# A change to a kernel

A Trainium2 kernel in raw Bass. Each change is traced through the code before it is run; then its result is given, and at the end why.

## The inputs

From the reference program:

~~~python
kernel_name = 'mk_gps_d2_gnn_r16_65ac3d'
~~~

The reference program's inputs, by name, type and shape:

~~~text
x: float32 [1250, 768]
src: int32 [21250]
dst: int32 [21250]
L0_gnn_W1: float32 [768, 768]
L0_gnn_a_src1: float32 [4, 192]
L0_gnn_a_dst1: float32 [4, 192]
L0_gnn_b1: float32 [768]
L0_gnn_W2: float32 [768, 768]
L0_gnn_a_src2: float32 [4, 192]
L0_gnn_a_dst2: float32 [4, 192]
L0_gnn_b2: float32 [768]
L0_mix_qkv_w: float32 [2304, 768]
L0_mix_qkv_b: float32 [2304]
L0_mix_proj_w: float32 [768, 768]
L0_mix_proj_b: float32 [768]
L0_mix_rf: float32 [256, 96]
L0_ffn_router_w: float32 [4, 768]
L0_ffn_router_b: float32 [4]
L0_ffn_w1: float32 [4, 768, 1536]
L0_ffn_b1: float32 [4, 1536]
L0_ffn_w2: float32 [4, 1536, 768]
L0_ffn_b2: float32 [4, 768]
L0_ffn_ln_g: float32 [768]
L0_ffn_ln_b: float32 [768]
L1_gnn_W1: float32 [768, 768]
L1_gnn_att_src1: float32 [768]
L1_gnn_att_dst1: float32 [768]
L1_gnn_b1: float32 [768]
L1_gnn_W2: float32 [768, 768]
L1_gnn_att_src2: float32 [768]
L1_gnn_att_dst2: float32 [768]
L1_gnn_b2: float32 [768]
L1_mix_Wq: float32 [768, 768]
L1_mix_bq: float32 [768]
L1_mix_Wk: float32 [768, 768]
L1_mix_bk: float32 [768]
L1_mix_Wv: float32 [768, 768]
L1_mix_bv: float32 [768]
L1_mix_Wo: float32 [768, 768]
L1_mix_bo: float32 [768]
L1_ffn_router_w: float32 [8, 768]
L1_ffn_w1: float32 [8, 128, 768]
L1_ffn_w2: float32 [8, 768, 128]
~~~

## The kernel

This version passes the check below. Parts that the changes do not touch are left out, as marked.

~~~python
import concourse.bass as bass
from concourse import mybir
from contextlib import ExitStack
F32 = mybir.dt.float32
BF16 = mybir.dt.bfloat16
U16 = mybir.dt.uint16
I32 = mybir.dt.int32
U32 = mybir.dt.uint32
ALU = mybir.AluOpType
ACT = mybir.ActivationFunctionType
AX = mybir.AxisListType.X
N, D = 1250, 768
T, NT = 125, 10
# ... lines 14 to 18 left out
CH = [(0, 500), (500, 500), (1000, 250)]
TG = [(0, 4), (4, 4), (8, 2)]
HALF = D // 2
# ... lines 22 to 25 left out
H0, C0 = 4, 192
MH, MD, RF = 8, 96, 256
# ... lines 28 to 30 left out
def front(layer):
# ... lines 32 to 34 left out
    for t in range(NT):
# ... lines 36 to 38 left out
        if layer == 1:
            seq += {7: [("rows", 0), ("step", 0)], 8: [("step", 1)], 9: [("step", 2)]}.get(t, [])
        if layer > 1:
            seq += {3: [("rows", 0)], 5: [("step", 0)], 7: [("step", 1)]}.get(t, [])
    if layer == 0:
        seq.append(("rows", 0))
    return seq
def plan():
    V, A = [], []
    def turned(stage, groups=range(3)):
        A.extend(("tr", stage, g, k) for g in groups for k in range(KD))
    def gat(layer):
        heads = H0 if layer < 2 else 1
        V.append(("sc", layer))
        def rows(h):
            A.extend(("p", layer, h, i, q) for i in range(2) for q in range(3))
        for what, i in front(layer):
            if what == "h":
                A.extend(("h", layer, i, half) for half in range(2))
            elif what == "asrow":
                A.extend(("asrow", layer, i, q) for q in range(3))
            elif what == "rows":
                rows(i)
        if heads > 1:
            for h in range(heads - 1):
                rows(h + 1)
            V.extend(("acc", layer, h, b) for h in range(heads) for b in range(5))
        else:
            V.extend(("acc", layer, g, i) for g in range(5) for i in range(4))
    turned("ln0")
# ... lines 69 to 73 left out
                if keys:
                    V.append(keys.pop(0))
    V.extend(keys)
    def qk(h):
        V.extend((x, h, c) for x in "qk" for c in range(3))
# ... lines 79 to 84 stand in the diff
        if h + 1 < MH:
            qk(h + 1)
        V.extend(("num", h, i) for i in range(2))
    turned("mix0")
    for t in range(NT):
        V.extend(("proj", t, half) for half in range(2))
        V.extend(("mask", t, g) for g in range(3))
    gat(0)
    turned("gat0")
    gat(1)
    turned("lnf")
    V.append(("logits",))
    for u in range(11):
        if u < 10:
# ... lines 99 to 107 stand in the diff
    V.extend(("kv1", i) for i in range(2))
    V.extend(("n1", t, i) for t in range(NT) for i in range(2))
    turned("mix1")
    V.extend(("proj1", t, half) for t in range(NT) for half in range(2))
    gat(2)
    turned("gat1")
    gat(3)
    turned("lng", (0, 1))
    A.extend(("g1", 0, i) for i in range(4))
    turned("lng", (2,))
    V.append(("router",))
    A.extend(("g1", 1, i) for i in range(4))
    V.append(("imp",))
    for c in range(6):
        if 1 < c < 5:
            A.extend(("g1", c, i) for i in range(4))
        if c < 5:
            V.extend(("gb", c, i) for i in range(4))
        if c > 0:
            V.extend(("g2", c - 1, i) for i in range(4))
    return V, A
def gps_kernel(nc, w, out):
    V_LIST, A_LIST = plan()
    V_AT = {name: i for i, name in enumerate(V_LIST)}
    A_AT = {name: i for i, name in enumerate(A_LIST)}
# ... lines 133 to 138 left out
    with ctx:
        def sem(name):
            return ctx.enter_context(nc.semaphore(name))
# ... lines 142 to 157 left out
        XT_AT, B_AT, C_AT, D_AT = 0, 7500, 15260, 22940
# ... lines 159 to 162 left out
        XT = mem(XT_AT, KD, N)
        Y = mem(C_AT, NT, D)
# ... lines 165 to 167 left out
        ROW = [mem(ROW_AT + i * D, D) for i in range(6)]
# ... lines 169 to 184 left out
        ASC, ADC, AS2, MX, EM, P1C, P2C = (small(H0, NT) for _ in range(7))
# ... lines 186 to 208 left out
        STATS4 = ROW[5][:, 0:NT * H0 * 6].rearrange("p (a b c) -> p a b c", a=NT, b=H0)
        V0 = mem(B_AT, NT, MH, MD + 1)
        AT = mem(B_AT, KD, N)
        QK_AT = F_AT
        QKW = [mem(QK_AT + i * 1152, 2, KD, MD) for i in range(2)]
        QT, KT, Q2, K2 = (mem(QK_AT + 2304 + i * N, N) for i in range(4))
# ... lines 215 to 226 left out
        RFT = in_d(RF)
# ... lines 228 to 230 left out
        HALVES = in_d(128)
# ... lines 232 to 250 left out
        WA_PART = [[mem(F_AT + at + i * n, n) for i in range(2)]
                   for at, n in ((12500, C0), (12500, C0), (9216, D), (10000, D))]
# ... lines 253 to 290 left out
        v_filled, a_filled = sem("v_filled"), sem("a_filled")
        v_drained, a_drained = sem("v_drained"), sem("a_drained")
        x_loaded, edges_loaded = [sem(f"x_loaded{i}") for i in range(5)], sem("edges_loaded")
        consts_made, zeros_made, zeros_written = sem("consts_made"), sem("zeros_made"), sem("zeros_written")
        stats_made, std_made, scale_made = sem("stats_made"), sem("std_made"), sem("scale_made")
        tile_normed, x_normed = sem("tile_normed"), sem("x_normed")
        pair_stats, pair_std, pair_normed = sem("pair_stats_made"), sem("pair_std_made"), sem("pair_normed")
# ... lines 298 to 304 left out
        slot_done = sem("residual_done")
        count_loaded = [sem("counts_loaded0"), sem("counts_loaded1")]
        count_summed = sem("counts_summed")
        mask_saved = sem("mask_saved")
# ... lines 309 to 314 stand in the diff
        as_made, p_made, h_ones = sem("source_scores_made"), sem("target_scores_made"), sem("h_ones_made")
        gatb_loaded = sem("gat1_bias_loaded")
        row_made, score_made = sem("slope_rows_made"), sem("scores_made")
        exp_made, et_made, et_used = sem("exp_made"), sem("weights_made"), sem("weights_used")
# ... lines 319 to 329 left out
        m1_small = sem("mix1_constants_loaded")
        te_made, te_used, kvb_zero = sem("phi_parts_made"), sem("phi_made"), sem("kv1_cleared")
        gw1_loaded, gw2_loaded, grw_loaded = sem("gw1_loaded"), sem("gw2_loaded"), sem("grouter_loaded")
        rl_made, re_made, rp_made, gates_made, ga_made = (sem("router_centred"), sem("router_exp"), sem("router_probs"),
                                                          sem("gates_made"), sem("gated_hidden"))
        dve_step, act_step, pool_step = sem("dve_step"), sem("act_step"), sem("pool_step")
        block = ctx.enter_context(nc.Block())
        NCONST = 15
        @block.tensor
        def _(pe):
            count = {"V": 0, "A": 0}
            def fill(ring, name):
                at, banks, drained = (V_AT, BANKS_V, v_drained) if ring == "V" else (A_AT, BANKS_A, a_drained)
                i = at[name]
                assert i == count[ring], (name, i, count[ring])
                count[ring] += 1
                if i >= len(banks):
                    pe.wait_ge(drained, i - len(banks) + 1)
                return banks[i % len(banks)]
            def mm(o, lhsT, rhs, start, stop, share=False):
                return pe.matmul(o, lhsT, rhs, start=start, stop=stop, skip_group_check=share)
            def turn(stage, source, ready, groups=range(3)):
                for g in groups:
                    t0, n = TG[g]
                    for k in range(KD):
                        ready(t0 + n - 1)
                        b = fill("A", ("tr", stage, g, k))
                        for i in range(n):
                            last = pe.transpose(b[:, i * T:(i + 1) * T], source[0:T, t0 + i, k * 128:(k + 1) * 128],
                                                IDENT[0:T, 0:T])
                        last.then_inc(a_filled, 1)
            def turned(stage, g=2):
                pe.wait_ge(a_drained, A_AT[("tr", stage, g, KD - 1)] + 1)
            def natural_product(ring, name, weight, n, xt, blocks=KD, n0=0, tile=0):
                b = fill(ring, name)
                for k in range(blocks):
                    last = mm(b[0:T, 0:n], xt[:, k, tile * T:(tile + 1) * T], weight[:, k, n0:n0 + n],
                              k == 0, k == blocks - 1)
                last.then_inc(v_filled if ring == "V" else a_filled, 1)
            pe.wait_ge(consts_made, NCONST)
            turn("ln0", Y, lambda t: pe.wait_ge(x_normed, t + 1))
            keys = list(range(NKEY))
            def key_rows():
                i = keys.pop(0)
                pe.wait_ge(keys_made, 1)
                b = fill("V", ("key", i))
# ... lines 376 to 380 left out
            turned("ln0")
            pe.wait_ge(wv_loaded, 16)
            for t in range(NT):
                for half in range(2):
                    natural_product("V", ("v", t, half), W, HALF, XT, n0=half * HALF, tile=t)
# ... lines 386 to 390 left out
            def qk(h):
                pe.wait_ge(qkw_loaded[h % 2], 16 * (h // 2 + 1))
                for i, x in enumerate("qk"):
                    for c, (n0, n) in enumerate(CH):
                        b = fill("V", (x, h, c))
                        for k in range(KD):
                            last = mm(b[0:MD, 0:n], QKW[h % 2][:, i, k, :], XT[:, k, n0:n0 + n], k == 0, k == KD - 1)
# ... lines 398 to 409 stand in the diff
                    for j in range(2):
# ... lines 411 to 421 stand in the diff
                b = fill("V", ("kv", h))
                for m in range(2):
                    for t in range(NT):
                        last = mm(b[:, m * 97:(m + 1) * 97], PK[0:T, t, m * 128:(m + 1) * 128], V0[0:T, t, h, :],
# ... lines 426 to 429 left out
                pe.wait_ge(a_drained, A_AT[("pq", h, 1, 2)] + 1)
                pe.wait_ge(v_drained, V_AT[("kv", h)] + 1)
                for i in range(2):
                    b = fill("V", ("num", h, i))
                    for j in range(5):
                        t = 5 * i + j
                        for m in range(2):
                            last = mm(b[0:T, j * 97:(j + 1) * 97], PQ[:, m, t * T:(t + 1) * T], KV0[:, m, :],
# ... lines 438 to 440 left out
            turn("mix0", Y, lambda t: None)
            turned("mix0")
            pe.wait_ge(wp_loaded, 16)
            for j in range(NT):
                for half in range(2):
                    natural_product("V", ("proj", j, half), W, HALF, AT, n0=half * HALF, tile=j)
                pe.wait_ge(count_summed, j + 1)
                for g, (t0, n) in enumerate(TG):
                    b = fill("V", ("mask", j, g))
# ... lines 450 to 453 left out
            def column_rows(name, col):
                for q, (t0, n) in enumerate(TG):
                    b = fill("A", name + (q,))
                    for i in range(n):
                        last = pe.transpose(b[:, i * T:(i + 1) * T], col[0:T, t0 + i:t0 + i + 1].to_broadcast([T, 128]),
                                            IDENT[0:T, 0:T])
                    last.then_inc(a_filled, 1)
            def gat_front(layer):
                heads = H0 if layer < 2 else 1
                weight = WG0 if layer == 0 else W
                pe.wait_ge(wa_made, layer + 1)
                b = fill("V", ("sc", layer))
                for t in range(NT):
                    for k in range(KD):
                        last = mm(b[0:T, t * 2 * heads:(t + 1) * 2 * heads], XT[:, k, t * T:(t + 1) * T],
# ... lines 469 to 471 left out
                for what, i in front(layer):
                    if what == "asrow":
                        pe.wait_ge(as_made, layer + 1)
                        column_rows(("asrow", layer, i), ASC[:, i, :])
                    elif what == "h":
                        for half in range(2):
                            natural_product("A", ("h", layer, i, half), weight, HALF, XT, n0=half * HALF, tile=i)
                    elif what == "rows":
                        pe.wait_ge(p_made, layer + 1)
                        rows(layer, i)
            def gat4(layer):
                gat_front(layer)
                pe.wait_ge(a_drained, A_AT[("h", layer, NT - 1, 1)] + 1)
                for h in range(H0):
                    banks = [None] * 5
                    for j in range(NT):
                        n = (layer * H0 + h) * NT + j
                        pe.wait_ge(et_made, n + 1)
                        for t in range(NT):
                            if j == 0 and t % 2 == 0:
                                banks[t // 2] = fill("V", ("acc", layer, h, t // 2))
                            o = banks[t // 2][0:T, (t % 2) * (C0 + 1):(t % 2 + 1) * (C0 + 1)]
                            last = mm(o, ET4[n % 4][0:T, t * T:(t + 1) * T], HN4[0:T, j, h, :],
                                      j == 0 and t % 2 == 0, j == NT - 1, share=True)
                            if j == NT - 1 and t % 2 == 1:
# ... lines 497 to 507 stand in the diff
                for g in range(5):
                    pe.wait_ge(et_made, 80 + (layer - 2) * 5 + g + 1)
                    for tt in range(2):
                        for p in range(2):
                            b = fill("V", ("acc", layer, g, 2 * tt + p))
                            n = HALF + p
                            for j in range(NT):
                                last = mm(b[0:T, 0:n], ET1[g % 2][0:T, j, tt * T:(tt + 1) * T],
# ... lines 516 to 518 left out
            pe.wait_ge(v_drained, V_AT[("acc", 0, H0 - 1, 4)] + 1)
            turn("gat0", Y, lambda t: None)
            turned("gat0")
            gat4(1)
            turn("lnf", Y, lambda t: pe.wait_ge(tile_normed, t + 1))
            pe.wait_ge(pooled, 1)
            pe.wait_ge(rw_loaded, 32)
            b = fill("V", ("logits",))
            for k in range(KD):
                last = mm(b[:, 0:4], POOLC[:, k:k + 1].to_broadcast([128, 128]), RW0[:, k, :], k == 0, k == KD - 1)
            last.then_inc(v_filled, 1)
            for u in range(11):
                if u < 10:
                    e, c = divmod(u, 5)
                    for i in range(6):
                        if c == 0:
                            pe.wait_ge(f1_first[i] if e == 0 else f1_loaded[e], 16)
                        b = fill("A", ("f1", u, i))
                        for j in range(2):
                            m = 2 * i + j
                            for k in range(KD):
                                last = mm(b[:, j * 250:(j + 1) * 250], W1[:, k, m * 128:(m + 1) * 128],
                                          XT[:, k, c * 250:(c + 1) * 250], k == 0, k == KD - 1)
                        last.then_inc(a_filled, 1)
                if u > 0:
# ... lines 544 to 546 left out
                    for i in range(4):
                        tt, half = divmod(i, 2)
                        b = fill("V", ("f2", u - 1, i))
                        for m in range(HM):
                            last = mm(b[0:T, 0:HALF], HB[(u - 1) % 2][:, m, tt * T:(tt + 1) * T],
                                      W2[:, m, half * HALF:(half + 1) * HALF], m == 0, m == HM - 1)
                        last.then_inc(v_filled, 1)
            def q1(c):
                n0, n = CH[c]
                for m in range(KD):
                    b = fill("A", ("q1", m, c))
# ... lines 558 to 568 stand in the diff
            pe.wait_ge(m1w[1], 16)
            for t in range(NT):
                for half in range(2):
                    natural_product("V", ("k1", t, half), WF[1], HALF, XT, n0=half * HALF, tile=t)
            pe.wait_ge(m1w[2], 16)
            for t in range(NT):
                for half in range(2):
                    natural_product("V", ("v1", t, half), WF[0], HALF, XT, n0=half * HALF, tile=t)
# ... lines 577 to 579 left out
            for i in range(2):
                b = fill("V", ("kv1", i))
                for j in range(3):
                    m = 3 * i + j
                    for t in range(NT):
                        last = mm(b[:, j * 129:(j + 1) * 129], K1[0:T, t, m * 128:(m + 1) * 128], V1[0:T, t, m, :],
# ... lines 586 to 588 left out
            for t in range(NT):
                for i in range(2):
                    b = fill("V", ("n1", t, i))
                    for j in range(3):
                        m = 3 * i + j
                        last = mm(b[0:T, j * 130:(j + 1) * 130], QT1[:, m, t * T:(t + 1) * T], KVB[:, m, :], True, True)
                    last.then_inc(v_filled, 1)
            pe.wait_ge(v_drained, V_AT[("n1", NT - 1, 1)] + 1)
            turn("mix1", K1, lambda t: None)
            turned("mix1")
            pe.wait_ge(m1w[3], 16)
            for t in range(NT):
                for half in range(2):
                    natural_product("V", ("proj1", t, half), WF[1], HALF, AT, n0=half * HALF, tile=t)
            gat1(2)
            pe.wait_ge(v_drained, V_AT[("acc", 2, 4, 3)] + 1)
            turn("gat1", Y, lambda t: None)
            turned("gat1")
            gat1(3)
            def up1(c):
                pe.wait_ge(gw1_loaded, 16)
                for i in range(4):
                    b = fill("A", ("g1", c, i))
                    for j in range(2):
                        e = 2 * i + j
                        for k in range(KD):
                            last = mm(b[:, j * 250:(j + 1) * 250], GW1[:, k, e * I1:(e + 1) * I1],
                                      XT[:, k, c * 250:(c + 1) * 250], k == 0, k == KD - 1)
                    last.then_inc(a_filled, 1)
            turn("lng", Y, lambda t: pe.wait_ge(tile_normed, 10 + t + 1), (0, 1))
            turned("lng", 0)
            up1(0)
            turn("lng", Y, lambda t: pe.wait_ge(tile_normed, 10 + t + 1), (2,))
            turned("lng")
            pe.wait_ge(grw_loaded, 16)
            b = fill("V", ("router",))
            for t in range(NT):
                for k in range(KD):
                    last = mm(b[0:T, t * E1:(t + 1) * E1], XT[:, k, t * T:(t + 1) * T], RWT[:, k, :], k == 0, k == KD - 1)
# ... lines 628 to 634 left out
            for c in range(6):
# ... lines 636 to 647 left out
                if c > 0:
                    pe.wait_ge(v_drained, V_AT[("gb", c - 1, 3)] + 1)
                    pe.wait_ge(gw2_loaded, 16)
                    for i in range(4):
                        tt, half = divmod(i, 2)
                        b = fill("V", ("g2", c - 1, i))
                        for e in range(E1):
                            last = mm(b[0:T, 0:HALF], GA[(c - 1) % 2][:, e, tt * T:(tt + 1) * T],
                                      GW2[:, e, half * HALF:(half + 1) * HALF], e == 0, e == E1 - 1)
                        last.then_inc(v_filled, 1)
            assert count == {"V": len(V_LIST), "A": len(A_LIST)}
        @block.scalar
        def _(act):
            count = [0]
            own = [0]
            def bank(name):
                i = A_AT[name]
                assert i == count[0], (name, i, count[0])
                count[0] += 1
                return BANKS_A[i % ABANKS]
            def turn(stage, into, bias=None, groups=range(3)):
                for g in groups:
                    t0, n = TG[g]
                    for k in range(KD):
                        act.wait_ge(a_filled, A_AT[("tr", stage, g, k)] + 1)
                        b = bank(("tr", stage, g, k))
                        o, i = into[:, k, t0 * T:(t0 + n) * T], b[:, 0:n * T]
                        if bias is None:
                            act.activation(o, i, ACT.Copy).then_inc(a_drained, 1)
                        else:
                            act.activation(o, i, ACT.Relu, bias=bias[:, k:k + 1]).then_inc(a_drained, 1)
# ... lines 679 to 682 left out
            def normalise(stage, g):
                t0, n = TG[g]
                act.wait_ge(scale_made, 3 * (stage - 1) + g + 1)
                for t in range(t0, t0 + n):
                    if t % 2 == 0:
                        act.wait_ge(y_stored[t // 2], 16 * stage)
                    act.activation(Y[0:T, t, :], Y[0:T, t, :], ACT.Identity, scale=RSTD[0:T, t:t + 1],
                                   bias=NMR[0:T, t:t + 1]).then_inc(tile_normed, 1)
            def pair_deviation(i):
                act.wait_ge(pair_stats, i + 1)
                s = slice(2 * (i // 2), 2 * (i // 2) + 2)
                act.activation(STD[0:T, s], VAR[0:T, s], ACT.Sqrt).then_inc(pair_std, 1)
            for g in range(3):
                deviation(0, g)
            turn("ln0", XT)
            def squares(h):
                for i, x in enumerate("qk"):
                    for c, (n0, n) in enumerate(CH):
                        act.wait_ge(v_drained, V_AT[(x, h, c)] + 1)
                        src, dst = ((QT, Q2), (KT, K2))[i]
                        act.activation(dst[0:MD, n0:n0 + n], src[0:MD, n0:n0 + n], ACT.Square).then_inc(squares_made, 1)
            squares(0)
            for h in range(MH):
# ... lines 706 to 712 stand in the diff
                    for j in range(2):
                        t = 2 * i + j
                        last = act.activation(PK[0:T, t, :], b[0:T, j * RF:(j + 1) * RF], ACT.Exp, bias=KN[0:T, t:t + 1])
                    last.then_inc(a_drained, 1)
                for m in range(2):
                    for c, (n0, n) in enumerate(CH):
                        act.wait_ge(a_filled, A_AT[("pq", h, m, c)] + 1)
                        b = bank(("pq", h, m, c))
                        act.activation(PQ[:, m, n0:n0 + n], b[:, 0:n], ACT.Exp).then_inc(a_drained, 1)
# ... lines 722 to 729 stand in the diff
                        act.activation(PROW[h % 2][i][:, t0 * T:(t0 + n) * T], b[:, 0:n * T],
                                       ACT.Copy).then_inc(a_drained, 1)
            def weigh(et):
                act.activation(et, et, ACT.Relu, scale=-1.0).then_inc(act_step, 1)
# ... lines 734 to 736 left out
            def step4(layer, i):
                n = layer * H0 * NT + i
                if i < H0 * NT:
                    h, j = divmod(i, NT)
                    act.wait_ge(a_drained, A_AT[("p", layer, h, 1, 2)] + 1)
                    if n >= 2:
                        act.wait_ge(score_made, n - 1)
                    act.activation(E24[n % 2][0:T, :], PROW[h % 2][1][0:T, :], ACT.Identity,
                                   bias=AS2[0:T, h, j:j + 1]).then_inc(row_made, 1)
# ... lines 746 to 753 stand in the diff
                act.wait_ge(score_made, n)
                if i < 5:
                    for j in range(NT):
                        last = act.activation(E21[0:T, j, :], PROW[0][1][0:T, i * 250:(i + 1) * 250], ACT.Identity,
# ... lines 758 to 761 left out
            def gat(layer):
                heads = H0 if layer < 2 else 1
                step = step4 if layer < 2 else step1
# ... lines 765 to 769 left out
                for what, i in front(layer):
                    if what == "h":
                        for half in range(2):
                            act.wait_ge(a_filled, A_AT[("h", layer, i, half)] + 1)
                            b = bank(("h", layer, i, half))
                            if heads > 1:
                                o = HN4[0:T, i, 2 * half:2 * half + 2, 0:C0]
# ... lines 777 to 779 left out
                            act.activation(o, v, ACT.Copy).then_inc(a_drained, 1)
                    elif what == "asrow":
                        if i > 1:
                            act.wait_ge(max_done, layer * H0 + i - 1)
                        for q, (t0, n) in enumerate(TG):
                            act.wait_ge(a_filled, A_AT[("asrow", layer, i, q)] + 1)
                            b = bank(("asrow", layer, i, q))
                            act.activation(ASROW[i % 2][:, t0 * T:(t0 + n) * T], b[:, 0:n * T],
                                           ACT.Copy).then_inc(a_drained, 1)
                    elif what == "rows":
                        rows(layer, i)
                    else:
                        step(layer, i)
                        done = i + 1
                for i in range(done, H0 * NT + 1 if layer < 2 else 6):
                    step(layer, i)
# ... lines 796 to 803 left out
            turn("gat0", XT, BC[0])
# ... lines 805 to 808 left out
            turn("lnf", XT, groups=(0,))
            deviation(1, 2)
            normalise(1, 2)
            turn("lnf", XT, groups=(1, 2))
            act.wait_ge(routed, 1)
            act.activation(GATE[:, 1:2], LV[:, 1:2], ACT.Exp).then_inc(gate_exp, 1)
            for u in range(10):
# ... lines 816 to 820 left out
                for i in range(6):
                    act.wait_ge(a_filled, A_AT[("f1", u, i)] + 1)
                    b = bank(("f1", u, i))
# ... lines 824 to 827 left out
                    last.then_inc(a_drained, 1)
                    if i > 0:
                        expo(i - 1)
                expo(5)
                act.wait_ge(t_made, u + 1)
                act.activation(EB, HB[u % 2], ACT.Gelu).then_inc(gelu_made, 1)
                if u >= 7:
# ... lines 835 to 843 stand in the diff
            act.wait_ge(act_step, own[0])
# ... lines 845 to 852 stand in the diff
                        act.wait_ge(te_used, n_te - 1)
                    e = TE[n_te % 2][:, 0:n]
                    act.activation(e, b[:, 0:n], ACT.Relu, scale=-1.0, bias=NBQ1[:, m:m + 1]).then_inc(act_step, 1)
                    own[0] += 1
                    act.activation(TR[n_te % 2][:, 0:n], b[:, 0:n], ACT.Relu, bias=BQ1[:, m:m + 1]).then_inc(a_drained, 1)
# ... lines 858 to 870 left out
            turn("mix1", AT)
            gat(2)
            act.wait_ge(grow_loaded[2], 48)
            turn("gat1", XT, BC[1])
            gat(3)
            turn("lng", XT, groups=(0,))
            deviation(2, 2)
            normalise(2, 2)
            turn("lng", XT, groups=(1,))
            def up1(c):
                for i in range(4):
                    act.wait_ge(a_filled, A_AT[("g1", c, i)] + 1)
                    b = bank(("g1", c, i))
                    act.activation(GA[c % 2][:, 2 * i:2 * i + 2, :], b[:, 0:500].rearrange("p (a b) -> p a b", a=2),
                                           ACT.Silu).then_inc(a_drained, 1)
            up1(0)
            turn("lng", XT, groups=(2,))
# ... lines 888 to 891 left out
            assert count[0] == len(A_LIST)
        @block.vector
        def _(dve):
            count = [0]
            own = [0]
            def bank(name):
                i = V_AT[name]
                assert i == count[0], (name, i, count[0])
                count[0] += 1
                return BANKS_V[i % VBANKS]
            def step(ins):
                ins.then_inc(dve_step, 1)
                own[0] += 1
                return own[0]
# ... lines 906 to 908 left out
            def now(ins):
                after(step(ins))
            def stats(t, src):
                s = STATS[0:T, t % 2]
                for i in range(2):
                    n = step(dve.bn_stats(s[:, i, :], src[:, i * HALF:(i + 1) * HALF]))
                after(n)
                return step(dve.bn_aggr(MV[0:T, t, :], s.rearrange("p a b -> p (a b)")))
# ... lines 917 to 919 left out
            def scale(stage, g):
                t0, n = TG[g]
                dve.wait_ge(std_made, 3 * stage + g + 1)
                s = slice(t0, t0 + n)
                now(dve.reciprocal(RSTD[0:T, s], STD[0:T, s]))
                dve.scalar_tensor_tensor(NMR[0:T, s], MV[0:T, s, 0], -1.0, RSTD[0:T, s], ALU.mult,
# ... lines 926 to 931 stand in the diff
                now(dve.reciprocal(RSTD[0:T, t0:t0 + n], STD[0:T, t0:t0 + n]))
                for t in range(t0, t0 + n):
                    normalise(Y[0:T, t, :], Y[0:T, t, :], t).then_inc(x_normed, 1)
            for t in range(NT):
                if t % 2 == 0:
                    dve.wait_ge(x_loaded[t // 2], 16)
                stats(t, Y[0:T, t, :])
# ... lines 939 to 944 left out
            dve.wait_ge(consts_made, NCONST)
            step(dve.tensor_copy(SRCF[0:T], SRCI[0:T]))
            step(dve.tensor_copy(TRASH[0:T], TRASHI[0:T]))
# ... lines 948 to 953 left out
            def key_group():
                i = keys.pop(0)
                dve.wait_ge(v_filled, V_AT[("key", i)] + 1)
                b = bank(("key", i))
                for j in range(min(KEYG, EC - i * KEYG)):
# ... lines 959 to 961 left out
                    step(dve.tensor_scalar(EQ[c % 2][0:T], row, KEY[0:T, c:c + 1], 0.0, ALU.is_equal, ALU.add,
                                           accum_out=COUNT[0:T, c:c + 1]))
                    ins = dve.scalar_tensor_tensor(EQL[c % 2][0:T], row, KEY[0:T, c:c + 1], LOWER[0:T], ALU.is_equal,
                                                   ALU.mult, accum_out=SEEN[0:T, c:c + 1])
                    if j < KEYG - 1 and c < EC - 1:
                        scratch[c % 2] = step(ins)
# ... lines 968 to 971 left out
                if i % 5 == 4 or i == NKEY - 1:
# ... lines 973 to 975 left out
                    step(dve.tensor_scalar(s(FIRSTF), s(SEEN), 1.0, None, ALU.min))
# ... lines 977 to 981 left out
            for t in range(NT):
                for half in range(2):
                    dve.wait_ge(v_filled, V_AT[("v", t, half)] + 1)
                    b = bank(("v", t, half))
                    dve.tensor_tensor(V0[0:T, t, 4 * half:4 * half + 4, 0:MD],
# ... lines 987 to 994 left out
            def qk(h):
                for i, x in enumerate("qk"):
                    for c, (n0, n) in enumerate(CH):
                        dve.wait_ge(v_filled, V_AT[(x, h, c)] + 1)
                        b = bank((x, h, c))
                        dve.tensor_scalar((QT, KT)[i][0:MD, n0:n0 + n], b[0:MD, 0:n], QKB[0:MD, i, h:h + 1],
                                                  float(MD) ** -0.5, ALU.add, ALU.mult).then_inc(v_drained, 1)
            qk(0)
            for h in range(MH):
# ... lines 1004 to 1008 left out
                for i in range(2):
# ... lines 1010 to 1015 left out
                    dve.tensor_tensor(Y[0:T, 5 * i:5 * i + 5, h * MD:(h + 1) * MD], v[:, :, 0:MD],
                                              r.unsqueeze(2).to_broadcast([T, 5, MD]), ALU.mult).then_inc(v_drained, 1)
# ... lines 1018 to 1023 left out
            def score_weights(layer, blocks):
# ... lines 1025 to 1030 left out
                for k in blocks:
                    for h in range(heads):
                        for i, row in enumerate((a_s, a_d)):
                            cols = slice(h * width, (h + 1) * width)
# ... lines 1035 to 1042 left out
            def project(name, slots, bias, between, before=lambda t: None):
                for t in range(NT):
# ... lines 1045 to 1052 left out
                    dve.wait_ge(v_drained, count[0])
# ... lines 1054 to 1078 left out
            def gat_front(layer):
                heads = H0 if layer < 2 else 1
                hs = slice(0, heads)
                dve.wait_ge(v_filled, V_AT[("sc", layer)] + 1)
                b = bank(("sc", layer))
                v = b[0:T, 0:2 * heads * NT].rearrange("p (t a h) -> p a h t", t=NT, a=2)
                step(dve.tensor_copy(ADC[0:T, hs], v[:, 1]))
                dve.tensor_copy(ASC[0:T, hs], v[:, 0]).then_inc(v_drained, 1)
                dve.wait_ge(v_drained, count[0])
                dve.tensor_scalar(AS2[0:T, hs], ASC[0:T, hs], SLOPE, None, ALU.mult).then_inc(as_made, 1)
                n = 0
                for h in range(heads):
                    dve.wait_ge(a_drained, A_AT[("asrow", layer, h, 2)] + 1)
                    for t in range(NT):
# ... lines 1093 to 1097 left out
                        if t < NT - 1:
                            tok[n % 2] = step(ins)
# ... lines 1100 to 1108 left out
                now(dve.tensor_tensor(P1C[0:T, hs], ADC[0:T, hs], EM[0:T, hs], ALU.subtract))
                dve.scalar_tensor_tensor(P2C[0:T, hs], ADC[0:T, hs], SLOPE, EM[0:T, hs], ALU.mult,
                                         ALU.subtract).then_inc(p_made, 1)
            heads_done = [0]
            def gat4(layer):
                gat_front(layer)
                dve.wait_ge(mask_saved, 32)
                def drain_head(h):
                    for k in range(5):
                        dve.wait_ge(v_filled, V_AT[("acc", layer, h, k)] + 1)
                        b = bank(("acc", layer, h, k))
                        v = b[0:T, 0:2 * (C0 + 1)].rearrange("p (a b) -> p a b", a=2)
                        r = RS[0:T, 2 * k:2 * k + 2]
                        now(dve.reciprocal(r, v[:, :, C0]))
                        cols = slice(h * C0, (h + 1) * C0)
                        if layer == 0:
                            dve.tensor_tensor(Y[0:T, 2 * k:2 * k + 2, cols], v[:, :, 0:C0],
                                              r.unsqueeze(2).to_broadcast([T, 2, C0]), ALU.mult).then_inc(v_drained, 1)
                            continue
                        if h == 0:
                            dve.wait_ge(y_loaded[k], 16)
                        for i in range(2):
                            t = 2 * k + i
                            last = dve.scalar_tensor_tensor(Y[0:T, t, cols], v[:, i, 0:C0], r[:, i:i + 1], Y[0:T, t, cols],
                                                            ALU.mult, ALU.add)
# ... lines 1134 to 1144 stand in the diff
                                step(dve.bn_aggr(MV[0:T, t, :], STATS4[0:T, t].rearrange("p a b -> p (a b)")))
                            if k in (1, 3, 4):
                                variance(stats_made, *TG[k // 2])
                            if k in (2, 4):
# ... lines 1149 to 1154 stand in the diff
                        h, j = divmod(i, NT)
                        m = n - 4
                        if m >= 0:
                            ml, mh, mj = m // (H0 * NT), m // NT % H0, m % NT
                            if mj < NT - 1:
                                dve.wait_ge(et_used, (ml * H0 + mh) * (NT - 1) + mj + 1)
# ... lines 1161 to 1173 left out
                drain_head(H0 - 1)
            def gat1(layer):
# ... lines 1176 to 1182 left out
                def drain_group(g):
                    for tt in range(2):
                        t = 2 * g + tt
                        dve.wait_ge(v_filled, V_AT[("acc", layer, g, 2 * tt)] + 1)
                        b0 = bank(("acc", layer, g, 2 * tt))
                        dve.wait_ge(v_filled, V_AT[("acc", layer, g, 2 * tt + 1)] + 1)
                        b1 = bank(("acc", layer, g, 2 * tt + 1))
                        r = RS[0:T, 2 * tt:2 * tt + 1]
                        now(dve.reciprocal(r, b1[0:T, HALF:HALF + 1]))
                        for p, b in enumerate((b0, b1)):
                            o = Y[0:T, t, p * HALF:(p + 1) * HALF]
                            if layer == 2:
                                dve.tensor_scalar(o, b[0:T, 0:HALF], r, None, ALU.mult).then_inc(v_drained, 1)
                                continue
                            dve.wait_ge(y_loaded[g], 32)
                            dve.scalar_tensor_tensor(o, b[0:T, 0:HALF], r, o, ALU.mult, ALU.add).then_inc(v_drained, 1)
                        if layer == 3:
                            dve.wait_ge(v_drained, count[0])
                            stats(t, Y[0:T, t, :])
# ... lines 1202 to 1226 left out
            for g, (n0, n) in enumerate(CH):
                dve.wait_ge(a_drained, A_AT[("tr", "lnf", g, KD - 1)] + 1)
# ... lines 1229 to 1236 left out
            dve.wait_ge(v_drained, count[0])
# ... lines 1238 to 1267 left out
            def clamp(u, i):
                dve.wait_ge(a_drained, A_AT[("f1", u, i)] + 1)
                s = slice(2 * i, 2 * i + 2)
                dve.tensor_scalar(TB[:, s, :], HB[u % 2][:, s, :], 30.0, None, ALU.min).then_inc(clamped, 1)
            def ratio(u, i):
# ... lines 1273 to 1278 left out
                ins = dve.tensor_tensor(t_, t_, x, ALU.mult)
# ... lines 1280 to 1288 left out
            def pair_output(c):
                dve.wait_ge(v_drained, count[0])
# ... lines 1291 to 1315 left out
            def pair_next(c):
# ... lines 1317 to 1319 left out
                for i in range(2):
                    t = 2 * c + i
                    normalise(Y[0:T, t, :], pair_slots[i], t).then_inc(pair_normed, 1)
# ... lines 1323 to 1367 left out
            for t in range(NT):
                for half in range(2):
                    cols = slice(half * HALF, (half + 1) * HALF)
                    dve.wait_ge(v_filled, V_AT[("k1", t, half)] + 1)
                    b = bank(("k1", t, half))
                    dve.tensor_tensor(K1[0:T, t, cols], b[0:T, 0:HALF], ROW[2][0:T, cols], ALU.add).then_inc(v_drained, 1)
                    dve.wait_ge(v_drained, count[0])
# ... lines 1375 to 1426 left out
            dve.wait_ge(v_drained, count[0])
# ... lines 1428 to 1436 left out
            step(dve.tensor_tensor(CM8[0:T], by_j, by_i, ALU.is_gt))
# ... lines 1438 to 1444 left out
            b = bank(("imp",))
            dve.tensor_scalar(RUN, b[:, 0:E1], 0.1, 0.91, ALU.mult, ALU.add).then_inc(v_drained, 1)
            dve.wait_ge(v_drained, count[0])
# ... lines 1448 to 1452 left out
            for c in range(6):
                if c < 5:
                    for i in range(4):
                        dve.wait_ge(a_drained, A_AT[("g1", c, i)] + 1)
                        dve.wait_ge(v_filled, V_AT[("gb", c, i)] + 1)
                        b = bank(("gb", c, i))
                        o = GA[c % 2][:, 2 * i:2 * i + 2, :]
                        dve.tensor_tensor(o, o, b[:, 0:500].rearrange("p (a b) -> p a b", a=2), ALU.mult).then_inc(v_drained, 1)
                if c > 0:
                    for i in range(4):
                        tt, half = divmod(i, 2)
                        dve.wait_ge(v_filled, V_AT[("g2", c - 1, i)] + 1)
                        b = bank(("g2", c - 1, i))
# ... lines 1466 to 1469 left out
                        if half == 1:
                            dve.wait_ge(v_drained, count[0])
                            dve.engine_nop().then_inc(slot_done, 1)
            assert count[0] == len(V_LIST)
        @block.gpsimd
        def _(pool):
            made = [0]
            def const(ins):
                ins.then_inc(consts_made, 1)
                made[0] += 1
            pool.memset(ZERO, 0.0).then_inc(zeros_made, 1)
            const(pool.memset(IDENT, 0.0))
            const(pool.memset(LOWER, 1.0))
            const(pool.memset(LT4, 1.0))
            const(pool.memset(ONES, 1.0))
            const(pool.memset(HALVES, -0.5))
            for i in range(4):
                const(pool.memset(IOTA4[:, i:i + 1], float(i)))
            const(pool.iota(TRASHI, pattern=[[0, 1]], base=N * N, channel_multiplier=1))
            pool.wait_ge(consts_made, 3)
            const(pool.affine_select(out=IDENT, in_=IDENT, compare_op=ALU.not_equal, fill=1.0, base=0,
                                     pattern=[[-1, 128]], channel_multiplier=1))
            const(pool.affine_select(out=LOWER, in_=LOWER, compare_op=ALU.is_gt, fill=0.0, base=0,
                                     pattern=[[-1, T]], channel_multiplier=1))
            const(pool.affine_select(out=LT4, in_=LT4, compare_op=ALU.is_gt, fill=0.0, base=0,
                                     pattern=[[1, 4], [-1, 4]], channel_multiplier=0))
            const(pool.memset(RS, 0.0))
            const(pool.memset(RS2, 0.0))
            assert made[0] == NCONST, made
            pool.memset(V0[0:T, :, :, MD:MD + 1], 1.0).then_inc(v_ones, 1)
# ... lines 1500 to 1509 left out
            pool.memset(HN4[0:T, :, :, C0:C0 + 1], 1.0).then_inc(h_ones, 1)
            pool.wait_ge(a_filled, A_AT[("q1", KD - 1, 2)] + 1)
# ... lines 1512 to 1520 left out
            pool.affine_select(out=LT8, in_=LT8, compare_op=ALU.is_gt, fill=0.0, base=0,
                               pattern=[[1, E1], [-1, E1]], channel_multiplier=0).then_inc(lt8_made, 1)
        @block.sync
        def _(sp):
# ... lines 1525 to 1530 left out
            def af(name):
                sp.wait_ge(a_filled, A_AT[name] + 1)
            x = w["x"]
            for i in range(5):
                load(Y[0:T, 2 * i:2 * i + 2, :], x[250 * i:250 * (i + 1), :].rearrange("(a p) d -> p a d", a=2), x_loaded[i])
# ... lines 1536 to 1538 left out
            load(RFT[0:MD], w["mix0_rf"], m0_small)
            load(QKB[0:MD], w["mix0_qkb"], m0_small)
# ... lines 1541 to 1620 left out
            sp.wait_ge(max_done, 2 * H0)
            tiles_load(res[XMID0])
            for i in range(5):
                sp.wait_ge(v_drained, V_AT[("acc", 1, H0 - 1, i)] + 1)
# ... lines 1625 to 1654 left out
            residual(1, res[X1], SLOT_F, res[X2], mixer_load, lambda t: sp.wait_ge(pair_normed, t + 1))
# ... lines 1656 to 1671 left out
            sp.wait_ge(max_done, 2 * H0 + 2)
# ... lines 1673 to 1714 left out
    for i, (layer, n) in enumerate(((0, 1), (0, 2), (1, 1), (1, 2))):
# ... lines 1716 to 1735 left out
~~~

## The check

Each version is built for the chip and then run in the instruction-level simulator with its race detector on. The run must end, and the outputs must be finite and agree with the reference within bounds. A version can fail by a data race, a semaphore race, a deadlock, NaN or inf, wrong values, a read of memory that it has not written, or a refusal by the build. The simulator fills memory that was never written with NaN and refuses most reads of bytes that still belong to an earlier tile.

## Change 1, to the kernel above

~~~diff
--- before.py
+++ after.py
@@ -79,6 +79,7 @@
     qk(0)
     for h in range(MH):
         A.append(("kn", h))
+        A.extend(("qn", h, c) for c in range(3))
         A.extend(("pk", h, i) for i in range(5))
         A.extend(("pq", h, m, c) for m in range(2) for c in range(3))
         V.append(("kv", h))
@@ -99,9 +100,9 @@
             A.extend(("f1", u, i) for i in range(6))
         if u > 0:
             V.extend(("f2", u - 1, i) for i in range(4))
-    turned("ln1", (0, 1))
+    turned("ln1", (0,))
     A.extend(("q1", m, 0) for m in range(KD))
-    turned("ln1", (2,))
+    turned("ln1", (1, 2))
     A.extend(("q1", m, c) for c in (1, 2) for m in range(KD))
     V.extend(("k1", t, half) for t in range(NT) for half in range(2))
     V.extend(("v1", t, half) for t in range(NT) for half in range(2))
@@ -309,6 +310,7 @@
         max_done = sem("maxima_made")
         b1_loaded, lt8_made = sem("b1_loaded"), sem("lt8_made")
         neg_loaded, ct_loaded = [sem(f"neg_loaded{i}") for i in range(5)], sem("ct_loaded")
+        norm_row_made = sem("norm_row_made")
         wa_made = sem("score_weights_made")
         gw_loaded = [sem(f"gat_weight_loaded{i}") for i in range(4)]
         grow_loaded = [sem(f"gat_rows_loaded{i}") for i in range(4)]
@@ -398,12 +400,16 @@
                         last.then_inc(v_filled, 1)
             qk(0)
             pe.wait_ge(m0_small, 64)
+            pe.wait_ge(norm_row_made, 1)
             for h in range(MH):
                 pe.wait_ge(squares_made, 6 * h + 6)
                 b = fill("A", ("kn", h))
                 for t in range(NT):
                     last = mm(b[0:T, t:t + 1], K2[0:MD, t * T:(t + 1) * T], HALVES[0:MD, 0:1], True, True)
                 last.then_inc(a_filled, 1)
+                for c, (n0, n) in enumerate(CH):
+                    b = fill("A", ("qn", h, c))
+                    mm(b[0:MD + 1, 0:n], HALVES[0:MD, 0:MD + 1], Q2[0:MD, n0:n0 + n], True, True).then_inc(a_filled, 1)
                 pe.wait_ge(v_drained, V_AT[("k", h, 2)] + 1)
                 for i in range(5):
                     b = fill("A", ("pk", h, i))
@@ -411,11 +417,12 @@
                         t = 2 * i + j
                         last = mm(b[0:T, j * RF:(j + 1) * RF], KT[0:MD, t * T:(t + 1) * T], RFT[0:MD, :], True, True)
                     last.then_inc(a_filled, 1)
+                pe.wait_ge(a_drained, A_AT[("qn", h, 2)] + 1)
                 for m in range(2):
                     for c, (n0, n) in enumerate(CH):
                         b = fill("A", ("pq", h, m, c))
-                        mm(b[:, 0:n], RFT[0:MD, m * 128:(m + 1) * 128], QT[0:MD, n0:n0 + n], True, False)
-                        mm(b[:, 0:n], HALVES[0:MD, :], Q2[0:MD, n0:n0 + n], False, True).then_inc(a_filled, 1)
+                        mm(b[:, 0:n], RFT[0:MD + 1, m * 128:(m + 1) * 128], QT[0:MD + 1, n0:n0 + n],
+                           True, True).then_inc(a_filled, 1)
                 pe.wait_ge(a_drained, A_AT[("pk", h, 4)] + 1)
                 pe.wait_ge(v_ones, 1)
                 pe.wait_ge(v_drained, V_AT[("v", NT - 1, 1)] + 1)
@@ -497,11 +504,11 @@
                                 last.then_inc(v_filled, 1)
                         if j < NT - 1:
                             last.then_inc(et_used, 1)
-                        if j == 4 and h + 1 < H0:
-                            rows(layer, h + 1)
-            def rows(layer, h):
-                column_rows(("p", layer, h, 0), P1C[:, h, :])
-                column_rows(("p", layer, h, 1), P2C[:, h, :])
+                        if j in (3, 5) and h + 1 < H0:
+                            rows(layer, h + 1, [j // 4])
+            def rows(layer, h, parts=range(2)):
+                for i in parts:
+                    column_rows(("p", layer, h, i), (P1C, P2C)[i][:, h, :])
             def gat1(layer):
                 gat_front(layer)
                 pe.wait_ge(a_drained, A_AT[("h", layer, NT - 1, 1)] + 1)
@@ -558,11 +565,11 @@
                     for k in range(KD):
                         last = mm(b[:, 0:n], WQ[:, k, m * 128:(m + 1) * 128], XT[:, k, n0:n0 + n], k == 0, k == KD - 1)
                     last.then_inc(a_filled, 1)
-            turn("ln1", Y, lambda t: pe.wait_ge(pair_normed, t + 1), (0, 1))
+            turn("ln1", Y, lambda t: pe.wait_ge(pair_normed, t + 1), (0,))
             turned("ln1", 0)
             pe.wait_ge(m1w[0], 16)
             q1(0)
-            turn("ln1", Y, lambda t: pe.wait_ge(pair_normed, t + 1), (2,))
+            turn("ln1", Y, lambda t: pe.wait_ge(pair_normed, t + 1), (1, 2))
             turned("ln1")
             q1(1)
             q1(2)
@@ -706,7 +713,11 @@
                 act.wait_ge(a_filled, A_AT[("kn", h)] + 1)
                 b = bank(("kn", h))
                 act.activation(KN[0:T, :], b[0:T, 0:NT], ACT.Copy).then_inc(a_drained, 1)
-                act.wait_ge(a_drained, count[0])
+                for c, (n0, n) in enumerate(CH):
+                    act.wait_ge(a_filled, A_AT[("qn", h, c)] + 1)
+                    b = bank(("qn", h, c))
+                    act.activation(QT[MD:MD + 1, n0:n0 + n], b[MD:MD + 1, 0:n], ACT.Copy).then_inc(a_drained, 1)
+                act.wait_ge(a_drained, A_AT[("kn", h)] + 1)
                 for i in range(5):
                     act.wait_ge(a_filled, A_AT[("pk", h, i)] + 1)
                     b = bank(("pk", h, i))
@@ -722,8 +733,8 @@
                 if h + 1 < MH:
                     squares(h + 1)
             turn("mix0", AT)
-            def rows(layer, h):
-                for i in range(2):
+            def rows(layer, h, parts=range(2)):
+                for i in parts:
                     for q, (t0, n) in enumerate(TG):
                         act.wait_ge(a_filled, A_AT[("p", layer, h, i, q)] + 1)
                         b = bank(("p", layer, h, i, q))
@@ -746,8 +757,8 @@
                 if i > 0:
                     act.wait_ge(score_made, n)
                     weigh(ET4[(n - 1) % 4][0:T, :])
-                if i < H0 * NT and j == 6 and h + 1 < H0:
-                    rows(layer, h + 1)
+                if i < H0 * NT and j in (5, 7) and h + 1 < H0:
+                    rows(layer, h + 1, [j // 6])
             def step1(layer, i):
                 n = 80 + (layer - 2) * 5 + i
                 act.wait_ge(a_drained, A_AT[("p", layer, 0, 1, 2)] + 1)
@@ -835,9 +846,9 @@
                     pair_deviation(2 * (u - 7) + 1)
                 if u >= 6:
                     pair_deviation(2 * (u - 6))
-            for i in range(7, 10):
-                pair_deviation(i)
-            turn("ln1", XT, groups=(0, 1))
+            pair_deviation(7)
+            turn("ln1", XT, groups=(0,))
+            pair_deviation(8)
             act.wait_ge(m1_small, 64)
             act.activation(NBQ1, BQ1, ACT.Copy, scale=-1.0).then_inc(act_step, 1)
             own[0] += 1
@@ -845,8 +856,10 @@
             n_te = 0
             for c, (n0, n) in enumerate(CH):
                 if c == 1:
-                    turn("ln1", XT, groups=(2,))
+                    turn("ln1", XT, groups=(1, 2))
                 for m in range(KD):
+                    if (c, m) == (0, 2):
+                        pair_deviation(9)
                     act.wait_ge(a_filled, A_AT[("q1", m, c)] + 1)
                     b = bank(("q1", m, c))
                     if n_te >= 2:
@@ -926,6 +939,7 @@
                                          ALU.mult).then_inc(scale_made, 1)
             def normalise(o, src, t):
                 return dve.tensor_scalar(o, src, MV[0:T, t, 0:1], RSTD[0:T, t:t + 1], ALU.subtract, ALU.mult)
+            dve.memset(RFT[MD:MD + 1, :], 1.0).then_inc(norm_row_made, 1)
             def normalise_x(g):
                 t0, n = TG[g]
                 dve.wait_ge(std_made, g + 1)
@@ -1134,11 +1148,13 @@
                             if i == 0:
                                 step(last)
                         last.then_inc(v_drained, 1)
+                        if h < H0 - 1 and k < 4:
+                            continue
                         dve.wait_ge(v_drained, count[0])
                         after(own[0])
-                        for i in range(2):
-                            step(dve.bn_stats(STATS4[0:T, 2 * k + i, h, :], Y[0:T, 2 * k + i, cols]))
                         if h == H0 - 1:
+                            for i in range(2):
+                                step(dve.bn_stats(STATS4[0:T, 2 * k + i, h, :], Y[0:T, 2 * k + i, cols]))
                             after(own[0])
                             for i in range(2):
                                 t = 2 * k + i
@@ -1149,6 +1165,9 @@
                                 scale(1, k // 2 - 1)
                     if layer == 1 and h == H0 - 1:
                         scale(1, 2)
+                    elif layer == 1:
+                        for t in range(NT):
+                            step(dve.bn_stats(STATS4[0:T, t, h, :], Y[0:T, t, h * C0:(h + 1) * C0]))
                 for i in range(H0 * NT + 1):
                     n = layer * H0 * NT + i
                     if i < H0 * NT:
~~~

### Trace

1. Hunks in order.
- plan: three `("qn", h, c)` entries after `("kn", h)`. The ln1 groups become (0,), then q1 chunk 0, then (1, 2).
- New semaphore `norm_row_made`.
- PE mixer 0: waits for `norm_row_made`. qn matmuls go from HALVES and Q2 into A banks, 97 partitions by 500/500/250 columns. It waits for the qn drain, and pq becomes one matmul over 97 rows.
- PE gat4: target rows split, part 0 after j=3 and part 1 after j=5. `rows` takes `parts`.
- PE ln1: groups regrouped.
- ACT mixer 0: drains qn into QT partition 96; the wait before pk names kn.
- ACT gat4: row parts at j=5 and j=7.
- ACT: deviation 7, turn group 0, deviation 8, then deviation 9 at q1 (c=0, m=2); groups (1, 2) turned at c=1.
- DVE: memset of RFT partition 96.
- DVE layer 1: heads 0 to 2 delay bn_stats until after all five k.

2. Ring order in mixer 0. The plan gives kn, qn×3, pk×5, pq×6 per head. PE fills kn, qn 0..2, pk, pq; ACT calls `bank` in the same order. Both asserts hold for h=0, a middle head and h=7. Is there a cycle at `pe.wait_ge(a_drained, A_AT[("qn", h, 2)] + 1)`? ACT drains qn before pk and needs only `a_filled` of qn, which PE issued earlier. No cycle appears.

3. qn operands. `HALVES[0:MD, 0:MD + 1]` is 96 rows by 97 columns inside a 128-wide tensor and is filled with -0.5 under `consts_made`. The output is 97 partitions, and 500 fp32 = 2000 bytes fits the 2048-byte bank. Every output partition holds -0.5·Σq². ACT reads `b[MD:MD + 1, 0:n]`, partition 96, a quadrant start, and writes QT partition 96. Input and output stay on the same partition. K2 and Q2 are both complete under `squares_made >= 6h+6`.

4. pq value. The old sum was RFᵀq plus -0.5·Σq². The new one contracts rows 0..95 the same way, and row 96 gives 1.0 × QT[96]. The norm now passes through QT's storage type before the exponential. Does that break the bounds? The term is common to all 256 features of one query, so any rounding of it scales numerator and denominator alike, and DVE divides them through `r`. Such an error would largely cancel; q also carries a 96^-0.5 factor, which keeps the term small.

5. First writes of the new row. RFT[96] is written by `dve.memset(RFT[MD:MD + 1, :], 1.0)` and PE waits for `norm_row_made`. The DMA loads `RFT[0:MD]`, a disjoint partition range. QT[96] chunks 0..2 are written before the qn 2 drain, which PE awaits. The three chunks cover 0..1250. Nothing unwritten reaches pq. The memset is one partition starting at 96, with no PSUM operand.

6. Overwrite of QT[96] for head h+1. ACT waits for `a_filled` of qn h+1, which PE issues after pq h. The Trainium skill's TensorE page says matmuls start and complete in program order, so the pq h reads have ended. Q2 is now last read by qn, earlier than before, and `squares(h + 1)` follows the pq drains on ACT. Earlier users of that F bytes range: the ACT write follows `squares_made`, which follows DVE's qk writes to the same columns. DVE's QT overwrite wait (lines 1004 to 1008) is left out, but pq remains the last reader of QT rows 0..95.

7. ACT's changed wait. `act.wait_ge(a_drained, count[0])` became `A_AT[("kn", h)] + 1`. All `a_drained` increments come from ACT, whose queue is strict FIFO, and the value is met only when the kn copy into KN has completed. KN is ready for the pk bias; qn results are not read by ACT. The wait is sufficient.

8. gat4 rows. PE j=3 gives 3//4=0 and j=5 gives 5//4=1. ACT j=5 gives 5//6=0 and j=7 gives 7//6=1. The plan order is i=0 q 0..2, then i=1 q 0..2, so the asserts hold. Can ACT step 5 starve PE j=3? Before rows, step 5 has issued row 5 and weighed ET 4. PE j=3 needs `et_made` for index 3. The lag is two steps, the same as the old 4/6 pair, and part 1 (5/7) keeps it. The next head's first step waits for `("p", layer, h, 1, 2)`, filled at j=7 of the previous head. PROW[(h+1)%2] held head h-1, whose scores are finished by ACT's earlier `score_made` waits. If PE's first fills depend on `drain_head`, DVE cannot pass iteration 4 without `et_used` of index 0, so that drain sits no later than iteration 4, while row 5 has already been issued before ACT stops.

9. ln1 regrouping. q1(0) reads XT 0:500, exactly group 0 (tiles 0..3). `turned("ln1", 0)` closes that. Groups 1 and 2 are turned before q1(1), under `turned("ln1")`. PE group 0 needs `pair_normed >= 4`; the deviations for the first two pairs were issued in the u loop.

10. Could the late deviation 9 deadlock? DVE may sit waiting for `pair_std` 10 before consuming phi parts. ACT runs m=0 (n_te=0) and m=1 (n_te=1) without a `te_used` wait, since `if n_te >= 2` is false. Deviation 9 is placed at m=2 before that wait, so this cycle does not form. Deviation 8 follows turn group 0; PE reaches that turn after f2 9, whose drain needs no deviation 8 as far as printed. ACT's `m1_small` and PE's `m1w[0]` now precede deviation 9. The sync lines that issue those loads, and their place against `pair_normed` waits, are left out. Likewise the addresses of TE and TR against the last residual slots are left out. Neither can be charged.

11. bn_stats hunk. Heads 0..2 in layer 1: k=0..3 continue, and k=4 waits for `v_drained` at count and for `after(own[0])`. That covers both tiles of every k, because i=0 is counted by `step` and i=1 by `v_drained`. The loop then writes STATS4[t, h] for t=0..9 from the head's columns. Head 3: each k waits, does its two bn_stats, `after(own[0])`, then bn_aggr over four heads, all of which are covered by that wait. Layer 0 takes its own continue and neither closing branch. The reciprocal slices differ per k, and `now` still orders each one before use. Values are unchanged.

12. Weighing. No printed line yields a race, wrong value or illegal operand. The riskiest new access is PE's 97-row read of QT, closed by `pe.wait_ge(a_drained, A_AT[("qn", h, 2)] + 1)` with `norm_row_made` for the other operand. The remaining exposure is the earlier start of q1 against unseen sync loads and buffer overlaps, which would show as a deadlock or a data race. The forecast is that the version passes.

Verdict before the run: it passes the check (chance of passing: 80 in 100).

### Result

The version passed the check.

## Why change 1 passed

A near version failed with a data race:

~~~text
RaceCondition: Serialization hazard (Pool instruction with Q7 core 6 writing SBUF partitions 96-111 then Pool instruction with Q7 core 0 writing SBUF partitions 96-111): the earlier instruction is Pool instruction #10 and engine Pool is only synchronized with Pool instructions through #4 when the current instruction issues; two Q7 cores both reading, or both writing, the same 16 SBUF partitions at the same time can corrupt data and hang the Pool engine (seen on trn2 hardware). Make the Pool engine wait for the earlier instruction's completion before it issues the current one.
Earlier instruction:
[cut]
~~~

From that version to this one:

~~~diff
--- before.py
+++ after.py
@@ -311,4 +311,5 @@
         b1_loaded, lt8_made = sem("b1_loaded"), sem("lt8_made")
         neg_loaded, ct_loaded = [sem(f"neg_loaded{i}") for i in range(5)], sem("ct_loaded")
+        norm_row_made = sem("norm_row_made")
         wa_made = sem("score_weights_made")
         gw_loaded = [sem(f"gat_weight_loaded{i}") for i in range(4)]
@@ -336,5 +337,5 @@
         dve_step, act_step, pool_step = sem("dve_step"), sem("act_step"), sem("pool_step")
         block = ctx.enter_context(nc.Block())
-        NCONST = 16
+        NCONST = 15
         @block.tensor
         def _(pe):
@@ -400,4 +401,5 @@
             qk(0)
             pe.wait_ge(m0_small, 64)
+            pe.wait_ge(norm_row_made, 1)
             for h in range(MH):
                 pe.wait_ge(squares_made, 6 * h + 6)
@@ -938,4 +940,5 @@
             def normalise(o, src, t):
                 return dve.tensor_scalar(o, src, MV[0:T, t, 0:1], RSTD[0:T, t:t + 1], ALU.subtract, ALU.mult)
+            dve.memset(RFT[MD:MD + 1, :], 1.0).then_inc(norm_row_made, 1)
             def normalise_x(g):
                 t0, n = TG[g]
@@ -1500,5 +1503,4 @@
             const(pool.memset(ONES, 1.0))
             const(pool.memset(HALVES, -0.5))
-            const(pool.memset(RFT[MD:MD + 1, :], 1.0))
             for i in range(4):
                 const(pool.memset(IOTA4[:, i:i + 1], float(i)))
~~~

The fragile point is who writes the ones row of RFT. The near version used `const(pool.memset(RFT[MD:MD + 1, :], 1.0))`, which starts at partition 96. Q7 cores count from the operand's start partition, so core 0 served 96-111.

The memsets just before it include `pool.memset(HALVES, -0.5)`. In an operand starting at partition 0, core 6 serves 96-111. No Pool wait separates them; the first is `pool.wait_ge(consts_made, 3)`, further down. The message reports this crossing: core 6 writing 96-111, then core 0 writing 96-111, with Pool synchronized only through #4. The later instruction is the RFT memset: it is the only Pool instruction that the diff removes, and the race went with it. #10 is likely the HALVES memset. Different tensors do not help: the rule, from the message, concerns the same 16 partitions. The Trainium skill's GPSIMD page adds that consecutive Pool instructions are no barrier between cores.

This version writes the row with `dve.memset(RFT[MD:MD + 1, :], 1.0).then_inc(norm_row_made, 1)`, so no Q7 core touches it. PE is ordered by `pe.wait_ge(norm_row_made, 1)`, and NCONST returns to 15 to match the Pool count. QT's new row is ordered separately by `pe.wait_ge(a_drained, A_AT[("qn", h, 2)] + 1)`.

On a chip. No chip run of this version is shown, and a pass in the simulator leaves that open.

The trace in hindsight. The forecast was right. Step 5 decided it for the ones row: DVE writer, disjoint load, PE wait. It never asked why that engine mattered, and step 12 ranked the QT read as riskiest, so the Pool core hazard was not reached.
Step 8 is false in "filled at j=7 of the previous head": PE fills part 1 at j=5 (5//4=1); ACT drains it at j=7.
Step 8's drain position, step 10's "as far as printed" and loads, step 4's QT storage type and step 6's QT overwrite wait rested on left-out lines or a guess. The pass settles, for the simulator, the rounding bounds, the early q1 start, the loads and the late deviation 9. No second fault was named.

To carry over. When a constant row starting at a non-zero partition is added, check which engine writes it: on Pool the Q7 cores count from the start partition, so without a wait it can cross a neighbouring instruction's cores on the same 16 partitions.
